# A change to a kernel

A Trainium2 kernel in raw Bass. Each change is traced through the code before it is run; then its result is given, and at the end why.

## The inputs

The reference program's inputs, by name, type and shape:

~~~text
x: float32 [8, 256, 512]
ctx_2048: float32 [8, 256, 512]
L0_xattn_Wq: float32 [512, 512]
L0_xattn_Wk: float32 [128, 512]
L0_xattn_Wv: float32 [128, 512]
L0_xattn_Wfc: float32 [512, 512]
L0_xattn_bfc: float32 [512]
L0_ffn_gate_w: float32 [32, 512]
L0_ffn_Wg: float32 [32, 512, 192]
L0_ffn_Wu: float32 [32, 512, 192]
L0_ffn_Wd: float32 [32, 192, 512]
L0_ffn_cWg: float32 [16, 512, 128]
L0_ffn_cWu: float32 [16, 512, 128]
L0_ffn_cWd: float32 [16, 128, 512]
~~~

## The kernel

This version passes the check below. Parts that the changes do not touch are left out, as marked.

~~~python
from contextlib import ExitStack
import concourse.bass as bass
from concourse import mybir
ALU = mybir.AluOpType
ACT = mybir.ActivationFunctionType
AX = mybir.AxisListType
F32 = mybir.dt.float32
I32 = mybir.dt.int32
U32 = mybir.dt.uint32
BF16 = mybir.dt.bfloat16
F16 = mybir.dt.float16
P = 128
D = 512
C = D // P
NB, S = 8, 256
TT = S // P
NT = NB * TT
H, G, DH = 32, 8, 16
J = H // 2
EPS = 1e-5
DMA = 16
ROWS_QK = 6 * DH
# ... lines 23 to 29 stand in the diff
STP = 3
VW = 2 * DH
def attention(nc, x_in, ctx_in, wq, wk, wv, wfc, bfc, xs, st_new, ident):
    with ExitStack() as ctx:
        sb = lambda n, s, d: ctx.enter_context(nc.sbuf_tensor(n, s, d))
        ps = lambda n, s: ctx.enter_context(nc.psum_tensor(n, s, F32))
        sem = lambda n: ctx.enter_context(nc.semaphore(n))
        Wq, Wfc = sb("Wq", [P, C, D], F32), sb("Wfc", [P, C, D], F32)
        Wk, Wv = sb("Wk", [P, C, P], F32), sb("Wv", [P, C, P], F32)
        Bfc = sb("Bfc", [P, D], F32)
        ctxT = [sb(f"ctxT{i}", [P, C, S], F32) for i in range(2)]
        st6 = sb("st6", [P, NT, 6], F32)
        mv = sb("mv", [P, NT, 2], F32)
        eps = sb("eps", [P, 1], F32)
# ... lines 44 to 47 left out
        q3 = [sb(f"q3{i}", [P, 3, C * S], BF16) for i in range(2)]
        k3 = [sb(f"k3{i}", [P, 3, S], BF16) for i in range(2)]
# ... lines 50 to 52 left out
        qst = [sb(f"qst{i}", [P, H, S], BF16) for i in range(2)]
        kst = [sb(f"kst{i}", [P, G, S], BF16) for i in range(2)]
        mx = [sb(f"mx{i}", [P, P], F32) for i in range(2)]
        nm = [sb(f"nm{i}", [4 * CH, 2, P], BF16) for i in range(2)]
# ... lines 57 to 66 left out
        w_loaded, passed = sem("a_loaded"), sem("passed")
        wk_loaded, wv_loaded, wq_loaded = sem("wk_loaded"), sem("wv_loaded"), sem("wq_loaded")
        GROUPS = tuple(zip(X_BEGINS, X_BEGINS[1:] + (NT,)))
        x_loaded = [sem(f"x_loaded{n}") for n in range(len(GROUPS))]
# ... lines 71 to 77 left out
        xt_empty, qp_empty, k_empty, v_empty = sem("xt_empty"), sem("qp_empty"), sem("k_empty"), sem("v_empty")
        mt_step, mt_empty = sem("mt_step"), sem("mt_empty")
        ov_empty, ovt_empty, ot_empty, fc_empty = sem("ov_empty"), sem("ovt_empty"), sem("ot_empty"), sem("fc_empty")
        rec_done = sem("rec_done")
        q_hi, q_mid, q_lo = sem("q_hi"), sem("q_mid"), sem("q_lo")
        k_hi, k_mid, k_lo = sem("k_hi"), sem("k_mid"), sem("k_lo")
        q_stacked, k_stacked = sem("q_stacked"), sem("k_stacked")
        q0_full, q0_hi, q0_empty, q0_mid, q0_lo = sem("q0_full"), sem("q0_hi"), sem("q0_empty"), sem("q0_mid"), sem("q0_lo")
        q0_stacked = [sem(f"q0_stacked{c}") for c in range(C)]
        s1_ready, max_done = sem("s1_ready"), sem("max_done")
        m_ready = [sem(f"m_ready{i}") for i in range(2)]
        st_ready, exp_done, av_done = sem("st_ready"), sem("exp_done"), sem("av_done")
        q0_ps = [stp[0][:, 0, :], stp[1][:, 0, :], stp[2][:, 0, :], ov[:, 0, :]]
        x0_ps = [s1[t][:, :, :].rearrange("p t s -> p (t s)") for t in range(TT)]
        def q_parts(b, n):
            return [q3[b % 2][:, l, n * 512:(n + 1) * 512] for l in range(3)]
        def q_counts(b, n):
            return (b - 1) * 2 + n
        def q0_parts(c):
            return [q3[0][:, l, c * S:(c + 1) * S] for l in range(3)]
# ... lines 98 to 110 stand in the diff
            def load_ctx(b):
                sp.dma_start(ctxT[b % 2][:, :, :], ctx_in[b]).then_inc(c_loaded[b % 2], DMA)
            load_x(0)
            load_ctx(0)
            sp.dma_start(Wk[:, :, :], wk).then_inc(wk_loaded, DMA)
            sp.dma_start(Wq[:, :, :], wq).then_inc(wq_loaded, DMA)
# ... lines 117 to 144 stand in the diff
                    load_ctx(b)
            def stack_max(n):
                b, c = n // NC, n % NC
                sp.wait_ge(mt_empty, n + 1)
                for l in range(2):
# ... lines 150 to 174 stand in the diff
            pool.wait_ge(ident_ready, 1)
            pool.affine_select(out=ident[:, :], in_=ident[:, :], compare_op=ALU.not_equal, fill=1.0, base=0,
                               pattern=[[-1, P]], channel_multiplier=1).then_inc(ident_ready, 1)
            for i in range(2):
                m = pool.memset(vx[i][:, :, :, DH:VW], 1.0)
            m.then_inc(vx_ready, 1)
            pool.wait_ge(vx_ready, 1)
            for i in range(2):
                m = pool.memset(kst[i][ROWS_QK:P, :, :], 1.0)
            m.then_inc(kst_ready, 1)
            pool.wait_ge(kst_ready, 1)
            def add_bias(b):
                for t in range(TT):
                    tile = b * TT + t
                    pool.wait_ge(xn_ready, tile + 1)
                    pool.tensor_tensor(xs[:, tile, :], xs[:, tile, :], Bfc[:, :], ALU.add).then_inc(xb_ready, 1)
# ... lines 191 to 194 left out
            def q_third(b, n):
                pool.wait_ge(q_mid, q_counts(b, n) + 1)
                pool.tensor_tensor(q_parts(b, n)[2], qres[n][:, :], q_parts(b, n)[1], ALU.subtract).then_inc(q_lo, 1)
            def k_third(b):
                pool.wait_ge(k_mid, b + 1)
                pool.tensor_tensor(k3[b % 2][:, 2, :], kres[:, :], k3[b % 2][:, 1, :], ALU.subtract).then_inc(k_lo, 1)
            k_third(0)
            for c in range(C):
                q0_third(c)
            k_third(1)
            q_third(1, 0)
            q_third(1, 1)
            pool.wait_ge(w_loaded, 2 * DMA)
            for b in range(NB):
                add_bias(b)
                if b < NB - 2:
                    q_third(b + 2, 0)
                    q_third(b + 2, 1)
                    k_third(b + 2)
        @block.scalar
        def _(act):
            def deviations(b):
                ts = slice(b * TT, b * TT + TT)
                act.wait_ge(var_ready, b + 1)
# ... lines 219 to 224 stand in the diff
            def x_evac(b, t):
                act.wait_ge(xt_full, b * TT + t + 1)
                act.copy(xnT[:, :, t * P:(t + 1) * P], turn_cols).then_inc(xt_empty, 1)
            def k_first(b):
                act.wait_ge(k_full, b + 1)
                if b >= 2:
                    act.wait_ge(k_stacked, (b - 1) * 6 * DMA)
                act.copy(k3[b % 2][:, 0, :], turn[:, 0:S]).then_inc(k_hi, 1)
            def v_evac(b):
                act.wait_ge(v_full, b + 1)
                if b >= 2:
                    act.wait_ge(av_done, (b - 1) * G)
                act.copy(vx[b % 2][:, :, :, 0:DH], side[:, 0:S].rearrange("p (t g d) -> p t g d", t=TT, g=G))\
# ... lines 238 to 241 left out
            def q_first(b, n):
                if n == 0 and b == 2:
                    for c in range(C):
                        act.wait_ge(q0_stacked[c], 6 * DMA)
                elif n == 0 and b > 2:
                    act.wait_ge(q_stacked, (b - 2) * 6 * DMA)
                act.wait_ge(qp_full, q_counts(b, n) + 1)
                act.copy(q_parts(b, n)[0], side[:, :]).then_inc(q_hi, 1)
# ... lines 250 to 255 left out
            def o_evac(b, t):
                act.wait_ge(ot_full, b * TT + t + 1)
                if b:
                    act.wait_ge(fc_full, (b - 1) * TT + t + 1)
                act.copy(oT[t][:, :, :], turn_cols).then_inc(ot_empty, 1)
            def exponentials(b, j):
# ... lines 262 to 264 left out
                for r in range(2):
                    n = b * H + 2 * j + r
                    act.wait_ge(st_ready, n + 1)
                    act.activation(pt[g % 2][:, 2 * (j % 2) + r, :, :], stp[n % STP][:, :, :], ACT.Exp,
                                   scale=DH ** -0.5).then_inc(exp_done, 1)
            act.preload_act_table_set("natural_log_exp_and_others")
            deviations(0)
            k_first(0)
            x0_evac(0)
            x0_evac(1)
            for c in range(C):
                q0_first(c)
            v_evac(0)
            deviations(1)
# ... lines 279 to 312 stand in the diff
        @block.vector
        def _(dve):
            dve.memset(eps[:, :], EPS)
            for i in range(2):
                m = dve.memset(mx[i][:, :], 0.0)
            m.then_inc(mx_clear, 1)
            def moments(b):
                if b * TT in X_BEGINS:
                    dve.wait_ge(x_loaded[X_BEGINS.index(b * TT)], DMA)
                for t in range(b * TT, b * TT + TT):
                    dve.bn_stats(st6[:, t, :], xs[:, t, :]).then_inc(stats, 1)
                for t in range(b * TT, b * TT + TT):
                    dve.wait_ge(stats, t + 1)
                    m = dve.bn_aggr(mv[:, t, :], st6[:, t, :])
                m.then_inc(var_ready, 1)
            def refine(b):
                ts = slice(b * TT, b * TT + TT)
                dve.wait_ge(root_ready, b + 1)
                dve.scalar_tensor_tensor(fix[:, 0, ts], mv[:, ts, 1], EPS, root[:, ts], ALU.add,
                                         ALU.mult).then_inc(fixed, 1)
                dve.wait_ge(fixed, 2 * b + 1)
                dve.scalar_tensor_tensor(fix[:, 1, ts], fix[:, 0, ts], -0.5, root[:, ts], ALU.mult,
                                         ALU.mult).then_inc(fixed, 1)
                dve.wait_ge(fixed, 2 * b + 2)
                dve.scalar_tensor_tensor(rstd[:, ts], fix[:, 1, ts], 1.5, root[:, ts], ALU.add,
                                         ALU.mult).then_inc(rstd_ready, 1)
                dve.wait_ge(rstd_ready, b + 1)
            def normalise(b, t):
                tile = b * TT + t
                if tile >= 2:
                    dve.wait_ge(xt_full, tile - 1)
                dve.tensor_scalar(xn[:, t, :], xs[:, tile, :], mv[:, tile, 0:1], rstd[:, tile:tile + 1],
                                  ALU.subtract, ALU.mult).then_inc(xn_ready, 1)
            def k_split(b):
                dve.wait_ge(k_hi, b + 1)
                if b:
                    dve.wait_ge(k_lo, b)
                dve.tensor_tensor(kres[:, :], turn[:, 0:S], k3[b % 2][:, 0, :], ALU.subtract).then_inc(k_empty, 1)
                dve.wait_ge(k_empty, b + 1)
                dve.tensor_copy(k3[b % 2][:, 1, :], kres[:, :]).then_inc(k_mid, 1)
# ... lines 353 to 358 left out
            def q_split(b, n):
                dve.wait_ge(q_hi, q_counts(b, n) + 1)
                if b == 1:
                    dve.wait_ge(q0_lo, 2 * n + 2)
                else:
                    dve.wait_ge(q_lo, q_counts(b, n) - 1)
                dve.tensor_tensor(qres[n][:, :], side[:, :], q_parts(b, n)[0], ALU.subtract).then_inc(qp_empty, 1)
                dve.wait_ge(qp_empty, q_counts(b, n) + 1)
                dve.tensor_copy(q_parts(b, n)[1], qres[n][:, :]).then_inc(q_mid, 1)
            def row_max(b, j):
                for r in range(2):
                    h = 2 * (j % CH) + r
                    dve.wait_ge(s1_ready, b * H + 2 * j + r + 1)
                    dve.tensor_reduce(mx[j // CH % 2][:, h:2 * G:G], s1[r][:, :, :], AX.X, ALU.max)\
                       .then_inc(max_done, 1)
            def split_max(n):
                dve.wait_ge(mt_full, n + 1)
                if n >= 2:
                    dve.wait_ge(m_ready[n % 2], n // 2 * 4 * DMA)
                dve.tensor_scalar(nm[n % 2][:, 0, :], turn[0:4 * CH, 0:P], -1.0, None, ALU.mult).then_inc(mt_step, 1)
                dve.wait_ge(mt_step, n + 1)
                dve.scalar_tensor_tensor(nm[n % 2][:, 1, :], turn[0:4 * CH, 0:P], -1.0, nm[n % 2][:, 0, :],
                                         ALU.mult, ALU.subtract).then_inc(mt_empty, 1)
            def weigh(b, p):
                pair = b * C + p
                dve.wait_ge(ovt_full, pair + 1)
                if p == 0 and b >= 2:
                    dve.wait_ge(ot_full, (b - 1) * TT)
                v = turn[:, :].rearrange("p (k e) -> p k e", e=VW)
                dve.reciprocal(rec[pair % 2][:, :, :], v[:, :, DH:DH + 1]).then_inc(rec_done, 1)
                dve.wait_ge(rec_done, pair + 1)
                dst = o[b % 2][:, :, :].rearrange("p t (g c d) -> p t g c d", c=C, d=DH)[:, :, :, p, :]
                dve.tensor_tensor(dst, v[:, :, 0:DH].rearrange("p (t k) d -> p t k d", t=TT),
                                  rec[pair % 2][:, :, :].rearrange("p (t k) d -> p t k d", t=TT)
                                  .broadcast_to([P, TT, 2 * C, DH]), ALU.mult).then_inc(ovt_empty, 1)
            def add_out(b, t):
                tile = b * TT + t
                dve.wait_ge(xb_ready, tile + 1)
                dve.wait_ge(fc_full, tile + 1)
                dve.tensor_tensor(xs[:, tile, :], side[:, :], xs[:, tile, :], ALU.add).then_inc(fc_empty, 1)
                dve.wait_ge(fc_empty, tile + 1)
                dve.bn_stats(st_new[:, tile, :], xs[:, tile, :])
            moments(0)
            refine(0)
            normalise(0, 0)
            normalise(0, 1)
# ... lines 405 to 425 stand in the diff
            for b in range(NB):
# ... lines 427 to 433 stand in the diff
                    if j == 4 and b < NB - 3:
# ... lines 435 to 454 stand in the diff
            add_out(NB - 1, 0)
            add_out(NB - 1, 1)
        @block.tensor
        def _(pe):
            def transpose_x0(t):
                pe.wait_ge(xn_ready, t + 1)
                for c in range(C):
                    m = pe.transpose(x0_ps[t][:, c * P:(c + 1) * P], xn[:, t, c * P:(c + 1) * P], ident[:, :])
                m.then_inc(xt_full, 1)
            def transpose_x(b, t):
                pe.wait_ge(xn_ready, b * TT + t + 1)
                for c in range(C):
                    m = pe.transpose(turn[:, c * P:(c + 1) * P], xn[:, t, c * P:(c + 1) * P], ident[:, :])
                m.then_inc(xt_full, 1)
# ... lines 469 to 472 left out
            def project_q(b, n, parts):
                if 0 in parts:
                    pe.wait_ge(xt_empty, b * TT + TT)
                for i in parts:
                    k, c = i // C, i % C
                    m = pe.matmul(side[:, k * S:(k + 1) * S], Wq[:, c, (2 * n + k) * P:(2 * n + k + 1) * P],
                                  xnT[:, c, :], start=(c == 0), stop=(c == C - 1))
                if 2 * C - 1 in parts:
                    m.then_inc(qp_full, 1)
            def project_k(b):
                pe.wait_ge(c_loaded[b % 2], (b // 2 + 1) * DMA)
                for c in range(C):
                    m = pe.matmul(turn[:, 0:S], Wk[:, c, :], ctxT[b % 2][:, c, :], start=(c == 0), stop=(c == C - 1))
                m.then_inc(k_full, 1)
# ... lines 487 to 492 left out
            def scores_for_max(b, j):
                if j == 0:
                    pe.wait_ge(k_stacked, b * 6 * DMA + 6 * DMA)
                if b == 0 and j % CH == 0:
                    pe.wait_ge(q0_stacked[j // CH], 6 * DMA)
                elif j == 0:
                    pe.wait_ge(q_stacked, b * 6 * DMA)
                for r in range(2):
                    n = b * H + 2 * j + r
                    if n >= 2:
                        pe.wait_ge(max_done, n - 1)
                    for t in range(TT):
                        m = pe.matmul(s1[r][:, t, :], qst[b % 2][0:ROWS_QK, head(j, r), t * P:(t + 1) * P],
                                      kst[b % 2][0:ROWS_QK, head(j, r) // C, :], start=True, stop=True)
                    m.then_inc(s1_ready, 1)
            def scores(b, j):
                if j % CH == 0:
                    n = b * NC + j // CH
                    pe.wait_ge(m_ready[n % 2], (n // 2 + 1) * 4 * DMA)
                for r in range(2):
                    n = b * H + 2 * j + r
                    if n >= STP:
                        pe.wait_ge(exp_done, n + 1 - STP)
                    for t in range(TT):
                        m = pe.matmul(stp[n % STP][:, t, :], kst[b % 2][0:ROWS_ST, head(j, r) // C, t * P:(t + 1) * P],
                                      qst[b % 2][0:ROWS_ST, head(j, r), :], start=True, stop=True)
                    m.then_inc(st_ready, 1)
            def values(b, g):
# ... lines 521 to 527 left out
                pe.wait_ge(exp_done, b * H + 4 * g + 4)
# ... lines 529 to 533 left out
            def transpose_max(n):
                pe.wait_ge(max_done, (n + 1) * 2 * CH)
                pe.transpose(turn[:, 0:P], mx[n % 2][:, :], ident[:, :]).then_inc(mt_full, 1)
            def transpose_values(b, p):
                pair = b * C + p
                pe.wait_ge(ov_empty, pair + 1)
                for t in range(TT):
                    for i in range(2):
                        m = pe.transpose(turn[:, (2 * t + i) * P:(2 * t + i + 1) * P],
                                         xo[pair % 2][:, i, t * P:(t + 1) * P], ident[:, :])
                m.then_inc(ovt_full, 1)
            def transpose_o(b, t):
                for c in range(C):
                    m = pe.transpose(turn[:, c * P:(c + 1) * P], o[b % 2][:, t, c * P:(c + 1) * P], ident[:, :])
                m.then_inc(ot_full, 1)
            def project_out(b, t, cs):
                for c in cs:
                    if c == 0:
                        pe.wait_ge(ot_empty, b * TT + t + 1)
                    m = pe.matmul(side[:, :], oT[t][:, c, :], Wfc[:, c, :], start=(c == 0), stop=(c == C - 1))
# ... lines 554 to 575 stand in the diff
                        else:
# ... lines 577 to 588 stand in the diff
                            pe.wait_ge(xt_empty, (b + 2) * TT + TT)
                        else:
                            pe.wait_ge(mt_empty, b * NC + 2)
                        transpose_values(b - 1, 3)
                    if b < NB - 2:
                        pe.wait_ge(v_empty, b + 2)
                        project_q(b + 2, 0, (0, 1))
# ... lines 596 to 607 stand in the diff
                        pe.wait_ge(qp_empty, q_counts(b + 2, 0) + 1)
                    elif b < NB - 1:
                        pe.wait_ge(v_empty, b + 2)
# ... lines 611 to 617 stand in the diff
                        pe.wait_ge(mt_empty, 3)
# ... lines 619 to 660 stand in the diff
            pe.wait_ge(wk_loaded, DMA)
            project_k(0)
            transpose_x0(0)
            transpose_x0(1)
            pe.wait_ge(wq_loaded, DMA)
            pe.wait_ge(xt_empty, TT)
            for k in range(C):
                project_q0(k)
# ... lines 669 to 705 stand in the diff
                    elif j and j % 2 == 0:
                        values(b, j // 2 - 1)
            values(NB - 1, G - 1)
            pe.wait_ge(ovt_empty, NB * C - 1)
            transpose_values(NB - 1, 3)
            pe.wait_ge(ovt_empty, NB * C)
            transpose_o(NB - 1, 0)
            pe.wait_ge(fc_empty, (NB - 1) * TT)
            project_out(NB - 1, 0, range(C))
            pe.wait_ge(ot_empty, NB * TT - 1)
            transpose_o(NB - 1, 1)
            pe.wait_ge(fc_empty, NB * TT - 1)
            project_out(NB - 1, 1, range(C))
# ... lines 719 to 725 left out
NW = 4
# ... lines 727 to 733 left out
def route(nc, gate_w, xs, st6, ident, xd, out, tabs, wts, W, w_loaded):
    tok, dst, slot_e, slot_buf, cum_i, turns = tabs
    with ExitStack() as ctx:
        sb = lambda n, s, d: ctx.enter_context(nc.sbuf_tensor(n, s, d))
        ps = lambda n, s: ctx.enter_context(nc.psum_tensor(n, s, F32))
        sem = lambda n: ctx.enter_context(nc.semaphore(n))
# ... lines 740 to 793 left out
        xt_full, xt_empty, lgT_full, lgT_ready, lg_full = (
# ... lines 795 to 800 left out
        def _(sp):
# ... lines 802 to 807 left out
            sp.dma_start(out[0:NT * P, :].rearrange("(t p) d -> p t d", p=P), xs[:, :, :]).then_inc(out_ready, DMA)
            sp.wait_ge(zeros_ready, 1)
            sp.dma_start(out[NT * P:(NT + 1) * P, :], zeros[:, :]).then_inc(out_ready, DMA)
            for p in range(NW):
                load_expert(sp, wts, W, w_loaded, 0, p)
# ... lines 813 to 847 left out
        def _(act):
            act.wait_ge(var_ready, 1)
            act.activation(std[:, :], mv[:, :, 1], ACT.Sqrt, bias=eps[:, :]).then_inc(std_ready, 1)
            with act.Fori(0, NT // 2) as i:
                for p in range(2):
                    t = i * 2 + p
                    act.wait_ge(xt_full, t + 1 + NX)
                    act.copy(xnT[p][:, :, :], xt_ps[p][:, :].rearrange("p (c t) -> p c t", c=C)).then_inc(xt_empty, 1)
# ... lines 856 to 865 left out
        def _(pe):
# ... lines 867 to 869 left out
            def transpose(t, p):
                pe.wait_ge(xn_ready, t + 1)
                if not (isinstance(t, int) and t < 2):
                    pe.wait_ge(xt_empty, t - 1)
# ... lines 874 to 876 left out
            def logits(t, p):
                pe.wait_ge(xt_empty, t + 1)
# ... lines 879 to 923 left out
        def _(dve):
# ... lines 925 to 937 left out
            def normalise(t, p):
                dve.wait_ge(xt_full, t + 1)
                dve.wait_ge(xn_stored[p], (t - p) * (DMA // NX) + DMA)
                dve.tensor_scalar(xn[p][:, :], xs[:, bass.ds(t, 1), :].rearrange("p a d -> p (a d)"),
                                  mv[:, bass.ds(t, 1), 0], rstd[:, bass.ds(t, 1)], ALU.subtract,
                                  ALU.mult).then_inc(xn_ready, 1)
# ... lines 944 to 947 left out
            for p in range(NX - 1):
                normalise(p, p)
            with dve.Fori(0, NT // NX - 1) as i:
                for p in range(NX):
                    normalise(i * NX + p + NX - 1, (p + NX - 1) % NX)
                    logits_evac(i * NX + p, p % 2)
            normalise(NT - 1, NX - 1)
# ... lines 955 to 1031 left out
            done(dve.tensor_scalar(dst[:, :], far[:, :], 1.0, None, ALU.subtract))
def experts(nc, ident, xd, out, tabs, wts, W, w_loaded):
    tok, dst, slot_e, slot_buf, cum_i, turns = tabs
    with ExitStack() as ctx:
        sb = lambda n, s, d: ctx.enter_context(nc.sbuf_tensor(n, s, d))
        ps = lambda n, s: ctx.enter_context(nc.psum_tensor(n, s, F32))
        sem = lambda n: ctx.enter_context(nc.semaphore(n))
# ... lines 1039 to 1052 left out
        idx_ready, x_loaded = sem("idx_ready"), [sem(f"xg_loaded{i}") for i in range(2)]
        xt_full, xt_empty, gu_full = sem("xt_full2"), sem("xt_empty2"), sem("gu_full")
# ... lines 1055 to 1060 left out
        def _(sp):
            def arrived(i, p):
                sp.wait_ge(w_loaded[p], i * DMA + DMA)
# ... lines 1064 to 1066 left out
            with sp.Fori(1, E_ // NW) as i:
                for p in range(NW):
                    last = sp.value_load(cum_i[0:1, bass.ds(i * NW + p - NW, 1)], min_val=1, max_val=NS)
                    sp.wait_ge(slots_done, last)
                    load_expert(sp, wts, W, w_loaded, i, p)
# ... lines 1072 to 1077 left out
        def _(pool):
            def gather(s, p):
# ... lines 1080 to 1085 left out
                pool.indirect_dma_start(xg[p][:, :], None, xd[:, :], bass.IndirectOffsetOnAxis(idx[p][:, :], 0))\
                    .then_inc(x_loaded[p], DMA)
            def add(s, p):
                pool.tensor_copy(yidx[p][:, :], dst[:, bass.ds(s, 1)]).then_inc(yi_ready, 1)
# ... lines 1090 to 1109 left out
            for p in range(2):
                pool.wait_ge(x_loaded[p], n * DMA + DMA)
        @block.scalar
        def _(act):
            def x_evac(s, p):
                act.wait_ge(xt_full, s + 1)
                act.copy(xT[p][:, :, :], xt_ps[p][:, :].rearrange("p (c t) -> p c t", c=C)).then_inc(xt_empty, 1)
# ... lines 1117 to 1125 left out
            def slot(s, p, first=False):
                silu(s, p)
                x_evac(s + 1, 1 - p)
                if not first:
                    y_evac(s - 1, 1 - p)
            x_evac(0, 0)
# ... lines 1132 to 1140 left out
        def _(dve):
# ... lines 1142 to 1144 left out
            def weights_of(s, p):
                e = dve.value_load(slot_e[0:1, bass.ds(s, 1)], min_val=0, max_val=E_ - 1)
                dve.wait_ge(x_loaded[p], (s - p) * (DMA // 2) + DMA)
# ... lines 1148 to 1169 left out
        def _(pe):
            def transpose_x(s, p):
                pe.wait_ge(x_loaded[p], (s - p) * (DMA // 2) + DMA)
                for c in range(C):
                    m = pe.transpose(xt_ps[p][:, c * P:(c + 1) * P], xg[p][:, c * P:(c + 1) * P], ident[:, :])
                m.then_inc(xt_full, 1)
            def gate_up(s, p, buf):
                pe.wait_ge(xt_empty, s + 1)
# ... lines 1178 to 1218 left out
def build(nc, t, out):
    xd = nc.dram_tensor("xd", (NT * P, XW), F32, kind="Internal").ap()
    with ExitStack() as ctx:
        sb = lambda n, s, d: ctx.enter_context(nc.sbuf_tensor(n, s, d))
        xs, ident = sb("xs", [P, NT, D], F32), sb("ident", [P, P], F32)
        st_new = sb("st_new", [P, NT, 6], F32)
        tabs = (sb("tok", [P, NS + 2], U32), sb("dst", [P, NS], U32), sb("slot_e", [P, NS + 2], I32),
                sb("slot_buf", [P, NS + 2], I32), sb("cum_i", [P, E_], I32), sb("turns", [P, 2], I32))
        w_loaded = [ctx.enter_context(nc.semaphore(f"w_loaded{i}")) for i in range(NW)]
        attention(nc, t["x"], t["ctx"], t["wq"], t["wk"], t["wv"], t["wfc"], t["bfc"], xs, st_new, ident)
        W = sb("W", [P, NW, WW], F32)
        route(nc, t["gate_w"], xs, st_new, ident, xd, out, tabs, t["wts"], W, w_loaded)
        experts(nc, ident, xd, out, tabs, t["wts"], W, w_loaded)
def kernel(**inputs):
# ... lines 1233 to 1236 left out
    order = np.arange(D).reshape(G, C, DH).transpose(1, 2, 0).reshape(-1)
    order_k = np.arange(P).reshape(G, DH).T.reshape(-1)
# ... lines 1239 to 1246 left out
    arrays = {
# ... lines 1248 to 1252 left out
        "wfc": rows_in(a["L0_xattn_Wfc"].T),
        "bfc": np.broadcast_to(a["L0_xattn_bfc"], (P, D)),
# ... lines 1255 to 1264 left out
~~~

## The check

Each version is built for the chip and then run in the instruction-level simulator with its race detector on. The run must end, and the outputs must be finite and agree with the reference within bounds. A version can fail by a data race, a semaphore race, a deadlock, NaN or inf, wrong values, a read of memory that it has not written, or a refusal by the build. The simulator fills memory that was never written with NaN and refuses most reads of bytes that still belong to an earlier tile.

## Change 1, to the kernel above

~~~diff
--- before.py
+++ after.py
@@ -23,7 +23,7 @@
 ROWS_ST = ROWS_QK + 2
 ROWS_OF_Q = ((0, 16, 32), (48, 64), (80,))
 ROWS_OF_K = ((0, 48, 80), (16, 64), (32,))
-X_BEGINS = (0, 2, 4, 10)
+X_BEGINS = (0, 2, 4, 6)
 LEAD = 8
 CH = 4
 NC = J // CH
@@ -98,13 +98,16 @@
         def head(j, r):
             return (2 * (j % CH) + r) * C + j // CH
         def maxima_of(b, j):
-            return b + (j + LEAD) // J, (j + LEAD) % J
+            if b == 0 and j < LEAD - CH:
+                return [(0, CH + 2 * j), (0, CH + 2 * j + 1)]
+            at = b * J + j + LEAD
+            return [(at // J, at % J)] if at < NB * J else []
         def chunk_at(b, j):
-            return (b * J + j + LEAD) // CH - 1
+            return b * NC + j // CH + 1
         block = ctx.enter_context(nc.Block())
+        xv = x_in.rearrange("(t p) d -> p t d", p=P)
         @block.sync
         def _(sp):
-            xv = x_in.rearrange("(t p) d -> p t d", p=P)
             def load_x(k):
                 t0, t1 = GROUPS[k]
                 sp.dma_start(xs[:, t0:t1, :], xv[:, t0:t1, :]).then_inc(x_loaded[k], DMA)
@@ -117,28 +120,19 @@
             sp.dma_start(Wv[:, :, :], wv).then_inc(wv_loaded, DMA)
             load_x(1)
             load_ctx(1)
-            def stack_k(b):
-                if b >= 2:
-                    sp.wait_ge(st_ready, (b - 1) * H)
+            load_x(2)
+            def stack_k0():
                 for n, ready in ((0, k_hi), (1, k_mid), (2, k_lo)):
-                    sp.wait_ge(ready, b + 1)
+                    sp.wait_ge(ready, 1)
                     for at in ROWS_OF_K[n]:
-                        dst = kst[b % 2][at:at + DH, :, :].rearrange("p g t -> p (g t)")
-                        sp.dma_start(dst, k3[b % 2][:, n, :]).then_inc(k_stacked, DMA)
+                        dst = kst[0][at:at + DH, :, :].rearrange("p g t -> p (g t)")
+                        sp.dma_start(dst, k3[0][:, n, :]).then_inc(k_stacked, DMA)
             def stack_q0(c):
                 for n, ready in ((0, q0_hi), (1, q0_mid), (2, q0_lo)):
                     sp.wait_ge(ready, c + 1)
                     for at in ROWS_OF_Q[n]:
                         dst = qst[0][at:at + DH, c::C, :]
                         sp.dma_start(dst, q0_parts(c)[n]).then_inc(q0_stacked[c], DMA)
-            def stack_q(b):
-                if b >= 2:
-                    sp.wait_ge(st_ready, (b - 1) * H)
-                for n, ready in ((0, q_hi), (1, q_mid), (2, q_lo)):
-                    sp.wait_ge(ready, q_counts(b, 1) + 1)
-                    for at in ROWS_OF_Q[n]:
-                        dst = qst[b % 2][at:at + DH, :, :].rearrange("p h t -> p (h t)")
-                        sp.dma_start(dst, q3[b % 2][:, n, :]).then_inc(q_stacked, DMA)
             def next_ctx(b):
                 if b < NB:
                     sp.wait_ge(v_full, b - 1)
@@ -150,25 +144,16 @@
                     for t in range(TT):
                         dst = qst[b % 2][ROWS_QK + l:ROWS_QK + l + 1, c::C, t * P:(t + 1) * P]
                         sp.dma_start(dst, nm[n % 2][t * G:(t + 1) * G, l, :]).then_inc(m_ready[n % 2], DMA)
-            stack_k(0)
-            stack_q0(0)
-            load_x(2)
-            for c in range(1, C):
+            stack_k0()
+            for c in range(C):
                 stack_q0(c)
-            sp.dma_start(Wfc[:, :, :], wfc).then_inc(w_loaded, DMA)
-            sp.dma_start(Bfc[:, :], bfc).then_inc(w_loaded, DMA)
-            load_x(3)
             stack_max(0)
-            stack_k(1)
-            stack_q(1)
             for b in range(NB):
-                if 0 < b < NB - 1:
-                    stack_k(b + 1)
-                    stack_q(b + 1)
-                next_ctx(b + 2)
                 for j in range(0, J, CH):
                     if chunk_at(b, j) < NB * NC:
                         stack_max(chunk_at(b, j))
+                    if j == CH:
+                        next_ctx(b + 2)
         @block.gpsimd
         def _(pool):
             pool.memset(ident[:, :], 0.0).then_inc(ident_ready, 1)
@@ -219,6 +204,18 @@
                 act.activation(lnv[:, ts], mv[:, ts, 1], ACT.Ln, bias=eps[:, :]).then_inc(ln_ready, 1)
                 act.wait_ge(ln_ready, b + 1)
                 act.activation(root[:, ts], lnv[:, ts], ACT.Exp, scale=-0.5).then_inc(root_ready, 1)
+            def stack_q(b, n):
+                if n == 0:
+                    act.wait_ge(st_ready, (b - 1) * H)
+                act.wait_ge((q_hi, q_mid, q_lo)[n], q_counts(b, 1) + 1)
+                for at in ROWS_OF_Q[n]:
+                    dst = qst[b % 2][at:at + DH, :, :].rearrange("p h t -> p (h t)")
+                    act.dma_start(dst, q3[b % 2][:, n, :]).then_inc(q_stacked, DMA)
+            def stack_k(b, n):
+                act.wait_ge((k_hi, k_mid, k_lo)[n], b + 1)
+                for at in ROWS_OF_K[n]:
+                    dst = kst[b % 2][at:at + DH, :, :].rearrange("p g t -> p (g t)")
+                    act.dma_start(dst, k3[b % 2][:, n, :]).then_inc(k_stacked, DMA)
             def x0_evac(t):
                 act.wait_ge(xt_full, t + 1)
                 act.copy(xnT[:, :, t * P:(t + 1) * P], x0_ps[t].rearrange("p (c t) -> p c t", c=C)).then_inc(xt_empty, 1)
@@ -279,34 +276,43 @@
             k_first(1)
             x_evac(1, 0)
             x_evac(1, 1)
+            act.dma_start(xs[:, X_BEGINS[3]:NT, :], xv[:, X_BEGINS[3]:NT, :]).then_inc(x_loaded[3], DMA)
+            act.dma_start(Wfc[:, :, :], wfc).then_inc(w_loaded, DMA)
+            act.dma_start(Bfc[:, :], bfc).then_inc(w_loaded, DMA)
             q_first(1, 0)
-            q_first(1, 1)
             deviations(2)
             for b in range(NB):
                 for j in range(J):
                     exponentials(b, j)
+                    if b == 0 and j == 0:
+                        q_first(1, 1)
+                    if b == 0 and j in (1, 2, 3):
+                        stack_k(1, j - 1)
+                        stack_q(1, j - 1)
+                    if 0 < b < NB - 1 and j < 3:
+                        stack_q(b + 1, j)
+                    if 0 < b < NB - 1 and 3 <= j < 6:
+                        stack_k(b + 1, j - 3)
+                    if j == 0 and b < NB - 2:
+                        x_evac(b + 2, 0)
                     if j == 1 and b:
                         ov_evac(b - 1, 3)
-                    if j == 1 and b < NB - 2:
-                        x_evac(b + 2, 0)
                     if j == 2 and b < NB - 2:
                         x_evac(b + 2, 1)
                     if j == 2 and b < NB - 1:
                         v_evac(b + 1)
-                    if j == 5 and b:
-                        o_evac(b - 1, 0)
                     if j == 5 and b < NB - 2:
                         q_first(b + 2, 0)
                     if j in (5, 9, 13):
                         ov_evac(b, j // 4 - 1)
-                    if j == 6 and b:
-                        o_evac(b - 1, 1)
-                    if j == 6 and b < NB - 3:
+                    if j in (6, 7) and b:
+                        o_evac(b - 1, j - 6)
+                    if j == 8 and b < NB - 3:
                         deviations(b + 3)
                     if j == 12 and b < NB - 2:
+                        k_first(b + 2)
+                    if j == 13 and b < NB - 2:
                         q_first(b + 2, 1)
-                    if j == 13 and b < NB - 2:
-                        k_first(b + 2)
             ov_evac(NB - 1, 3)
             o_evac(NB - 1, 0)
             o_evac(NB - 1, 1)
@@ -405,21 +411,18 @@
             k_split(0)
             for c in range(C):
                 q0_split(c)
+            row_max(0, 0)
             moments(1)
             refine(1)
             normalise(1, 0)
             normalise(1, 1)
-            for j in range(LEAD):
-                if j == 1:
-                    k_split(1)
-                if j == 4:
-                    split_max(0)
-                    q_split(1, 0)
-                if j == 5:
-                    moments(2)
-                if j == 7:
-                    q_split(1, 1)
-                row_max(0, j)
+            row_max(0, 1)
+            k_split(1)
+            row_max(0, 2)
+            row_max(0, 3)
+            split_max(0)
+            moments(2)
+            q_split(1, 0)
             refine(2)
             normalise(2, 0)
             normalise(2, 1)
@@ -427,7 +430,9 @@
                 for j in range(J):
                     if j == 0 and b >= 2:
                         add_out(b - 2, 1)
-                    if j % CH == 0 and chunk_at(b, j) < NB * NC:
+                    if b == 0 and j == 1:
+                        q_split(1, 1)
+                    if j % CH == (2 if b == 0 and j < CH else 1) and chunk_at(b, j) < NB * NC:
                         split_max(chunk_at(b, j))
                     if j == 3 and b:
                         weigh(b - 1, 3)
@@ -435,20 +440,23 @@
                         moments(b + 3)
                     if j == 6 and b < NB - 2:
                         q_split(b + 2, 0)
-                    if j in (7, 11, 15):
-                        weigh(b, j // 4 - 1)
-                    if j == 8 and b < NB - 3:
-                        refine(b + 3)
-                    if j in (8, 9) and b < NB - 3:
-                        normalise(b + 3, j - 8)
+                    if j == 8:
+                        weigh(b, 0)
                     if j == 10 and b:
                         add_out(b - 1, 0)
+                    if j == 10:
+                        weigh(b, 1)
+                    if j == 11 and b < NB - 3:
+                        refine(b + 3)
+                    if j in (11, 12) and b < NB - 3:
+                        normalise(b + 3, j - 11)
                     if j == 13 and b < NB - 2:
+                        k_split(b + 2)
+                    if j == 14 and b < NB - 2:
                         q_split(b + 2, 1)
-                    if j == 14 and b < NB - 2:
-                        k_split(b + 2)
-                    b1, j1 = maxima_of(b, j)
-                    if b1 < NB:
+                    if j == 14:
+                        weigh(b, 2)
+                    for b1, j1 in maxima_of(b, j):
                         row_max(b1, j1)
             add_out(NB - 2, 1)
             weigh(NB - 1, 3)
@@ -554,22 +562,16 @@
                 if C - 1 in cs:
                     m.then_inc(fc_full, 1)
             def side_items(b, j):
-                if j % CH == 0 and chunk_at(b, j) < NB * NC:
-                    if j == 0 and b:
+                if b == 0 and j == 0:
+                    pe.wait_ge(qp_empty, 1)
+                    project_q(1, 1, range(2 * C))
+                if j == 0 and b < NB - 2:
+                    if b:
                         pe.wait_ge(ovt_empty, b * C - 1)
-                    elif j == 0:
-                        pe.wait_ge(xt_empty, 2 * TT)
-                    elif j == 4 and b:
-                        pe.wait_ge(ovt_empty, b * C)
-                    elif j == 4:
-                        pe.wait_ge(xt_empty, 3 * TT)
                     else:
-                        pe.wait_ge(ovt_empty, b * C + j // 4 - 1)
-                    transpose_max(chunk_at(b, j))
+                        pe.wait_ge(mt_empty, 1)
+                    transpose_x(b + 2, 0)
                 if j == 1:
-                    if b < NB - 2:
-                        pe.wait_ge(mt_empty, b * NC + 2)
-                        transpose_x(b + 2, 0)
                     if b < NB - 1:
                         if b >= 2:
                             pe.wait_ge(fc_empty, (b - 1) * TT)
@@ -577,12 +579,24 @@
                             pe.wait_ge(qp_empty, q_counts(b + 1, 1) + 1)
                         pe.wait_ge(c_loaded[(b + 1) % 2], ((b + 1) // 2 + 1) * DMA)
                         project_v(b + 1, 0)
+                    if b:
+                        if b < NB - 2:
+                            pe.wait_ge(xt_empty, (b + 2) * TT + 1)
+                        else:
+                            pe.wait_ge(ovt_empty, b * C - 1)
+                        transpose_max(chunk_at(b, j))
                 if j == 2:
                     if b < NB - 2:
-                        pe.wait_ge(xt_empty, (b + 2) * TT + 1)
+                        if b:
+                            pe.wait_ge(mt_empty, b * NC + 2)
+                        else:
+                            pe.wait_ge(xt_empty, 2 * TT + 1)
                         transpose_x(b + 2, 1)
                     if b < NB - 1:
                         project_v(b + 1, 1)
+                    if b == 0:
+                        pe.wait_ge(xt_empty, 3 * TT)
+                        transpose_max(chunk_at(0, j))
                 if j == 3:
                     if b:
                         if b < NB - 2:
@@ -596,12 +610,17 @@
                 if j == 4 and b < NB - 2:
                     project_q(b + 2, 0, (2, 3, 4))
                 if j == 5:
-                    if b:
-                        pe.wait_ge(mt_empty, b * NC + 3)
-                        transpose_o(b - 1, 0)
                     if b < NB - 2:
                         project_q(b + 2, 0, (5, 6, 7))
+                    if b:
+                        pe.wait_ge(ovt_empty, b * C)
+                    else:
+                        pe.wait_ge(mt_empty, 2)
+                    transpose_max(chunk_at(b, j))
                 if j == 6 and b:
+                    pe.wait_ge(mt_empty, b * NC + 3)
+                    transpose_o(b - 1, 0)
+                if j == 7 and b:
                     pe.wait_ge(ot_empty, (b - 1) * TT + 1)
                     transpose_o(b - 1, 1)
                     if b < NB - 2:
@@ -611,7 +630,7 @@
                     else:
                         pe.wait_ge(fc_empty, (b - 1) * TT)
                     project_out(b - 1, 0, (0,))
-                if j == 7:
+                if j == 8:
                     if b:
                         pe.wait_ge(ot_empty, b * TT)
                     else:
@@ -619,42 +638,46 @@
                     transpose_values(b, 0)
                     if b:
                         project_out(b - 1, 0, (1,))
-                if j == 8 and b:
-                    project_out(b - 1, 0, (2,))
-                if j == 9 and b:
-                    project_out(b - 1, 0, (3,))
-                if j == 10 and b < NB - 2:
+                if j == 9:
+                    if b:
+                        project_out(b - 1, 0, (2, 3))
+                    pe.wait_ge(ovt_empty, b * C + 1)
+                    transpose_max(chunk_at(b, j))
+                if j == 10:
+                    pe.wait_ge(mt_empty, b * NC + 4)
+                    transpose_values(b, 1)
+                if j == 11 and b < NB - 2:
                     if b:
                         pe.wait_ge(fc_empty, (b - 1) * TT + 1)
                     else:
                         pe.wait_ge(qp_empty, q_counts(b + 2, 0) + 1)
                     project_q(b + 2, 1, (0, 1, 2))
-                if j == 11:
-                    pe.wait_ge(mt_empty, b * NC + 4)
-                    transpose_values(b, 1)
+                if j == 12 and b < NB - 2:
+                    pe.wait_ge(ovt_empty, b * C + 2)
+                    project_k(b + 2)
+                if j == 13:
                     if b < NB - 2:
-                        project_q(b + 2, 1, (3, 4))
-                if j == 12 and b < NB - 2:
-                    project_q(b + 2, 1, (5, 6, 7))
-                if j == 13 and b < NB - 2:
-                    pe.wait_ge(mt_empty, b * NC + 5)
-                    project_k(b + 2)
+                        project_q(b + 2, 1, (3, 4, 5, 6, 7))
+                    if b < NB - 1:
+                        if b < NB - 2:
+                            pe.wait_ge(k_empty, b + 3)
+                        else:
+                            pe.wait_ge(ovt_empty, b * C + 2)
+                        transpose_max(chunk_at(b, j))
+                if j == 14:
+                    if b < NB - 1:
+                        pe.wait_ge(mt_empty, b * NC + 5)
+                    else:
+                        pe.wait_ge(ovt_empty, b * C + 2)
+                    transpose_values(b, 2)
                 if j == 14 and b:
                     if b < NB - 2:
                         pe.wait_ge(qp_empty, q_counts(b + 2, 1) + 1)
                     else:
                         pe.wait_ge(fc_empty, (b - 1) * TT + 1)
-                    project_out(b - 1, 1, (0, 1))
-                if j == 15:
-                    if b < NB - 2:
-                        pe.wait_ge(k_empty, b + 3)
-                    elif b < NB - 1:
-                        pe.wait_ge(mt_empty, b * NC + 5)
-                    else:
-                        pe.wait_ge(ovt_empty, b * C + 2)
-                    transpose_values(b, 2)
-                    if b:
-                        project_out(b - 1, 1, (2, 3))
+                    project_out(b - 1, 1, (0,))
+                if j == 15 and b:
+                    project_out(b - 1, 1, (1, 2, 3))
             pe.wait_ge(ident_ready, 2)
             for _ in range(20):
                 pe.transpose(turn[:, 0:P], ident[:, :], ident[:, :])
@@ -669,37 +692,29 @@
             pe.wait_ge(wv_loaded, DMA)
             project_v(0, 0)
             project_v(0, 1)
-            pe.wait_ge(k_empty, 1)
-            project_k(1)
             pe.wait_ge(mx_clear, 1)
-            for j in range(LEAD):
+            for j in range(CH):
                 scores_for_max(0, j)
                 if j == 0:
+                    pe.wait_ge(k_empty, 1)
+                    project_k(1)
+                if j == 1:
                     pe.wait_ge(k_empty, 2)
                     transpose_x(1, 0)
-                if j == 1:
+                if j == 2:
                     pe.wait_ge(xt_empty, TT + 1)
                     transpose_x(1, 1)
-                if j == 2:
                     pe.wait_ge(v_empty, 1)
                     project_q(1, 0, range(C))
-                if j == 3:
-                    project_q(1, 0, range(C, 2 * C))
-                    pe.wait_ge(xt_empty, 2 * TT)
-                    transpose_max(0)
-                if j == 5:
-                    pe.wait_ge(qp_empty, 1)
-                    project_q(1, 1, range(C))
-                if j == 6:
-                    project_q(1, 1, range(C, 2 * C))
+            project_q(1, 0, range(C, 2 * C))
+            transpose_max(0)
             pe.wait_ge(kst_ready, 1)
             pe.wait_ge(w_loaded, 2 * DMA)
             for b in range(NB):
                 for j in range(J):
                     scores(b, j)
                     side_items(b, j)
-                    b1, j1 = maxima_of(b, j)
-                    if b1 < NB:
+                    for b1, j1 in maxima_of(b, j):
                         scores_for_max(b1, j1)
                     if j == 0 and b:
                         values(b - 1, G - 1)
~~~

### Trace

**Step 1. Hunks in diff order.**
- `X_BEGINS` becomes (0, 2, 4, 6): the groups of `xs` loads and `x_loaded[2]`, `x_loaded[3]`.
- `maxima_of` returns lists; `chunk_at` becomes `b * NC + j // CH + 1`; `xv` moves out of the sync block.
- Sync: keeps `stack_k0`, `stack_q0`, `stack_max`; `load_x(2)` moves earlier; `next_ctx` moves to after `j == CH`.
- Scalar: gains `stack_q`, `stack_k` (`qst`, `kst`, `q_stacked`, `k_stacked`) and the loads of `xs` group 3, `Wfc`, `Bfc`; evacuations move.
- Vector: shorter prologue; `split_max`, `weigh`, `refine`, `normalise`, `k_split`, `q_split` move in `j`.
- Tensor: `side_items` is reordered over the `turn` and `side` banks; the prologue runs CH maxima rather than LEAD.

**Step 2. Loads.** Does every `x_loaded` group have a reader that waits? The groups are tiles 0-2, 2-4, 4-6 and 6-16. `moments(b)` waits when `b * TT in X_BEGINS`, so b = 0, 1, 2, 3. Tiles from 8 on follow the wait of b = 3 on the same engine. `w_loaded` still gets two increments of 16, now from scalar, before that engine's loop. Scalar reaches them after `x_evac(1, 1)`, which tensor serves in its prologue, before its own `pe.wait_ge(w_loaded, 2 * DMA)`. No cycle is found here.

**Step 3. Prologue.** Do tensor, scalar and vector meet in order?
- Tensor runs maxima 0, then `project_k(1)` behind `k_empty` 1, which `k_split(0)` gives.
- Maxima 1 need `max_done` 1 and 2, from `row_max(0, 0)`.
- `transpose_x(1, 0)` needs `k_empty` 2. Vector reaches `k_split(1)` after `row_max(0, 1)`, whose scores are already issued, and `k_first(1)` stands before `x_evac(1, 0)` on scalar.
- Maxima 2 and 3 follow `row_max(0, 1)` and `row_max(0, 2)`.
- `transpose_max(0)` needs `max_done` 8, which four `row_max` calls give, and `turn` is free because `project_q(1, 0, range(C))` has waited for `xt_empty` 4.
- Then `m_ready[0]` comes from `stack_max(0)` on sync after `mt_empty` 1.

The prologue ends.

**Step 4. DMAs moved to scalar.** Could one batch's increments meet another batch's wait, or overwrite operands still being read? `stack_q(b, 0)` waits for `st_ready, (b - 1) * H`, so all `scores(b - 2, ·)` have completed. Tensor's matmuls complete in program order, as the Trainium skill's TensorE page states. Between b = 0 and 1, `scores_for_max(1, 0)` runs at (0, 8) and waits for `q_stacked` 96. `stack_q(2, 0)` waits for `st_ready` 32, which is later in tensor's order, so the first six DMAs have fully landed. `stack_k(b + 1, ·)` follows `stack_q(b + 1, 0)` on the same sequencer, and `scores_for_max(b, 0)` has taken the previous `k_stacked` total. For `stack_k(1, 0)`, scalar is past `exponentials(0, 1)`, hence past tensor's wait for `k_stacked` 96. That closes both semaphores.

**Step 5. First trips of the main loop, b = 0.**
- j = 0: tensor issues `scores(0, 0)`, waits for `qp_empty` 1 (`q_split(1, 0)` before the vector loop), projects q(1, 1), waits for `mt_empty` 1 and transposes x(2, 0). Scalar runs `exponentials(0, 0)`, `q_first(1, 1)`, `x_evac(2, 0)`. Maxima 4 and 5 follow.
- j = 1: `project_v(1, 0)` waits for `qp_empty` 2; vector does `q_split(1, 1)` first at j = 1. Maxima 6 and 7 follow.
- j = 2: `transpose_x(2, 1)` waits for `xt_empty` 5. `transpose_max(1)` waits for `xt_empty` 6 and `max_done` 16, which rows 0 to 7 give. Vector's `split_max(1)` stands before `row_max(0, 8)`.
- j = 5: `transpose_max(2)` waits for `mt_empty` 2 and `max_done` 24; vector splits chunk 2 at j = 5.

`mx[0]` is rewritten by row 8 only after `split_max(0)`, and `mx[1]` by row 12 after `split_max(1)`. These trips advance.

**Step 6. b = 0, j = 8 to 12.**
- j = 8: `transpose_values(0, 0)` is served by `weigh(0, 0)` at vector j = 8.
- j = 9: `transpose_max(3)` waits for `ovt_empty` 1, and `split_max(3)` follows at vector j = 9.
- j = 10: `transpose_values(0, 1)` waits for `mt_empty` 4, and `weigh(0, 1)` follows.
- j = 12: `project_k(2)` waits for `ovt_empty` 2, then signals `k_full`. Scalar's `k_first(2)` at j = 12 gives `k_hi` 3.

All have their partners at or before the same point.

**Step 7. b = 0, j = 13.** Tensor's lines are:
~~~python
                        if b < NB - 2:
                            pe.wait_ge(k_empty, b + 3)
...
                        transpose_max(chunk_at(b, j))
~~~
So tensor waits for `k_empty` 3 before `transpose_max(4)`, which raises `mt_full` to 5. Who raises `k_empty` to 3? `k_split(b)` increments it once per batch and then itself waits for `b + 1`; 0 and 1 are done, and batch 2 is the third.

Where is `k_split(2)` in vector's order? At j = 13 the list reads:
~~~python
                    if j % CH == (2 if b == 0 and j < CH else 1) and chunk_at(b, j) < NB * NC:
                        split_max(chunk_at(b, j))
...
                    if j == 13 and b < NB - 2:
                        k_split(b + 2)
~~~
13 % 4 = 1, and since j is not below CH the selector is 1. `chunk_at(0, 13)` = 0 + 3 + 1 = 4, below 32. Vector therefore calls `split_max(4)` first, whose opening line is `dve.wait_ge(mt_full, n + 1)`, that is 5.

Could `mt_full` be 5 already? `transpose_max` is its printed incrementer, and chunks 0 to 3 have given 4. Could `k_empty` be raised elsewhere? The printed increment is only in `k_split`; a spare one would also defeat that routine's own `wait_ge(k_empty, b + 1)`.

Vector thus waits for tensor's transpose, and tensor waits for the `k_split(2)` queued behind that vector wait. Both queues issue in order, so neither moves.

**Step 8. Does another order rescue it?** The two vector calls sit in one engine's program, and no scheduler reorders raw instruction streams. Before the change, `k_split(b + 2)` was at j = 14 and the split at `j % CH == 0`, with the chunk's transpose at j = 12, before `project_k`. The move placed the transpose after `project_k` but left the split before `k_split`. The cycle does not depend on timing.

**Step 9. Remaining places.** At j = 14, `transpose_values(b, 2)` waits for `mt_empty, b * NC + 5`, which matches chunk b * NC + 4. In b = 1 the j = 0 to 3 sequence on `turn` (`ovt_empty` 3, `xt_empty` 7, `mt_empty` 6, `xt_empty` 8) matches its last readers. `next_ctx(2)` waits for `v_full` 1, already given. Lines left out around `values` and `exponentials` are not judged.

**Step 10. Weighing.** No unordered access was found before (0, 13). The circular wait of step 7 is certain on every schedule and stops the first batch: tensor on `k_empty` 3, vector on `mt_full` 5, the rest starving behind them. The forecast is a deadlock.

Verdict before the run: it deadlocks (chance of passing: 3 in 100).

### Result

The version deadlocked.

~~~text
DeadlockException: Deadlock detected!
simulate(): machine quiescent with 21 timeline(s) still parked — deadlock:
  core 0 I-128: parked on SemWait { wait: SyncWait { sync_type: semaphore, id: 140, ant_name: Some("mt_empty"), wait_mode: sem_ge_imm, wait_value: Some(5), wait_reg: None }, receive_overhead_ns: 0 }
  core 0 I-1607: parked on SemWait { wait: SyncWait { sync_type: semaphore, id: 131, ant_name: Some("mt_full"), wait_mode: sem_ge_imm, wait_value: Some(5), wait_reg: None }, receive_overhead_ns: 11 }
  core 0 I-2987: parked on SemWait { wait: SyncWait { sync_type: semaphore, id: 137, ant_name: Some("k_empty"), wait_mode: sem_ge_imm, wait_value: Some(3), wait_reg: None }, receive_overhead_ns: 12 }
  core 0 I-314: parked on SemWait { wait: SyncWait { sync_type: semaphore, id: 147, ant_name: Some("q_mid"), wait_mode: sem_ge_imm, wait_value: Some(4), wait_reg: None }, receive_overhead_ns: 35 }
[cut]
~~~

## Trying a fix

Step 7 found it: `mt_full` 5 is vector's `split_max(4)`, `k_empty` 3 tensor's wait before `transpose_max(4)`, `mt_empty` 5 sync's `stack_max(4)`. A repair must put `k_split(b + 2)` before that split, which keeps the new order on `turn`.

~~~diff
--- before.py
+++ after.py
@@ -433,4 +433,6 @@
                     if b == 0 and j == 1:
                         q_split(1, 1)
+                    if j == 13 and b < NB - 2:
+                        k_split(b + 2)
                     if j % CH == (2 if b == 0 and j < CH else 1) and chunk_at(b, j) < NB * NC:
                         split_max(chunk_at(b, j))
@@ -451,6 +453,4 @@
                     if j in (11, 12) and b < NB - 3:
                         normalise(b + 3, j - 11)
-                    if j == 13 and b < NB - 2:
-                        k_split(b + 2)
                     if j == 14 and b < NB - 2:
                         q_split(b + 2, 1)
~~~

`k_split(2)` needs `k_hi` 3, which `project_k(2)` and `k_first(2)` give at j = 12 without any vector step of j = 13. It raises `k_empty` to 3, tensor then raises `mt_full` to 5, and `split_max(4)` follows. Batches 1 to 5 repeat this; batch 6 takes the `ovt_empty` branch. No count or buffer changes. The risk is a later fault that the deadlock hid, in left-out lines or in the DMAs moved to scalar. Chance of passing: 85 in 100.

The patched version passed the check.

The run confirms that `k_split(b + 2)` ahead of the split breaks the cycle, and no hidden fault showed; the patched version was not run on a chip. It cures the fault and gives up only the split-first order on vector, which tensor's order rules out. The try's "must put" is too strong: tensor could instead transpose chunk 4 before `project_k(2)`, with its waits changed, at the price of the new order on `turn`.

## Why change 1 failed

The deciding rule, from the code: each engine takes its own waits in program order. Before the change, chunk 4's transpose stood at j = 12 behind `ovt_empty` 2, and `project_k(2)` then waited for `mt_empty` 5, so the split needed nothing from `k_split`. A chip would hang too (not run); the Trainium skill's page on debugging hangs names unsatisfiable semaphore waits as a cause.

The trace in hindsight. Step 7 decided the case and holds, as does step 8. The result confirms steps 3, 5 and 6 as far as reaching (0, 13). The one-incrementer claim for `k_empty` covers printed lines only, as step 7 says, and the parked wait agrees with it. Step 9 left `values` and `exponentials` unjudged because lines are missing; the patched version passed with those lines as they were, so the check found no second fault behind the deadlock.

To carry over. When an engine's steps are moved so that its waits and increments come in a new order, as here on one shared PSUM tile, list the partner engine's calls in their order. Check that the call whose increment the first engine awaits does not stand behind a wait for something that the first engine gives only after its own wait.
